# A change to a kernel

A Trainium2 kernel in raw Bass. Each change is traced through the code before it is run; then its result is given, and at the end why.

## The inputs

The reference program's inputs, by name, type and shape:

~~~text
L0_attn_x: float32 [8, 512, 256]
L0_attn_W_attn: float32 [256, 768]
L0_attn_b_attn: float32 [768]
L0_attn_W_proj: float32 [256, 256]
L0_attn_b_proj: float32 [256]
L0_attn_bias_table: float32 [32, 16]
L0_ffn_Wg: float32 [8, 256]
L0_ffn_W1: float32 [8, 512, 256]
L0_ffn_b1: float32 [8, 512]
L0_ffn_A1: float32 [8, 16, 256]
L0_ffn_B1: float32 [8, 512, 16]
L0_ffn_W2: float32 [8, 256, 512]
L0_ffn_b2: float32 [8, 256]
L0_ffn_A2: float32 [8, 16, 512]
L0_ffn_B2: float32 [8, 256, 16]
L0_ffn_W3: float32 [8, 512, 256]
L0_ffn_b3: float32 [8, 512]
L0_ffn_A3: float32 [8, 16, 256]
L0_ffn_B3: float32 [8, 512, 16]
L0_c: float32 [8, 256]
L0_wmod: float32 [256, 1536]
~~~

## The kernel

This version passes the check below. Parts that the changes do not touch are left out, as marked.

~~~python
from contextlib import ExitStack
import numpy as np
import concourse.bass as bass
from concourse import mybir
F32 = mybir.dt.float32
F32R = mybir.dt.float32r
I32 = mybir.dt.int32
U32 = mybir.dt.uint32
ALU = mybir.AluOpType
ACT = mybir.ActivationFunctionType
AX = mybir.AxisListType
P = 128
B, T, C = 8, 512, 256
H = 16
D = C // H
E, R, HID = 8, 16, 512
TT = T // P
KC = C // P
HK = HID // P
HH = H // 2
# ... lines 21 to 24 left out
FT = 256
REGION = B * T + 2 * FT
# ... lines 27 to 30 left out
P_AT = {3: 0, 2: 512, 1: 896, 0: 1152}
TR_AT = {0: (0, 0), 1: (1, 0), 3: (1, 384), 2: (2, 0)}
PT_AT = {0: 0, 1: 512, 3: 896, 2: 1024}
TR_SLOT = [(0, 512), (512, 512), (1024, 256)]
NPROB = 1280
STEPS = H
AUX_PRO = ["hT0", "hT1", "q", "k"]
# ... lines 38 to 55 left out
    before = step_tasks(kind, i, [AUX_MID]) if place else step_tasks(kind, i - 1, [AUX_END])
# ... lines 57 to 60 left out
    pro, first, loop, last = len(AUX_PRO), len(tasks("first")), len(tasks("loop")), len(tasks("last"))
# ... lines 62 to 100 left out
def setup(nc, sem, w_attn, b_qk, b_v, w_proj, b_proj, bias_table, onehot, wg, cT, wmod, mod_d, k):
    with ExitStack() as ctx:
        def sb(name, shape, dt=F32):
            return ctx.enter_context(nc.sbuf_tensor(name, shape, dt))
# ... lines 105 to 108 left out
        bv_col = sb("bv_col", [P, KC])
        wm_rows = sb("wm_rows", [P, KC, 4, C])
        sign = sb("sign", [B, 2, C])
# ... lines 112 to 117 stand in the diff
        mod_ps = ctx.enter_context(nc.psum_tensor("mod_ps", [P, 512], F32))
        row_ps = ctx.enter_context(nc.psum_tensor("row_ps", [P, 2, 512], F32))
# ... lines 120 to 127 stand in the diff
        def _(sp):
            sp.dma_start(table[0:NBUCKET, :], bias_table).then_inc(loaded, 16)
            sp.dma_start(oh_line[:], onehot).then_inc(loaded, 16)
# ... lines 131 to 133 left out
            sp.dma_start(k.bqk[:], b_qk.rearrange("(m p) -> p m", p=P), allow_slow_non_contiguous=True).then_inc(loaded, 16)
            sp.dma_start(bv_col[:], b_v.rearrange("(m p) -> p m", p=P), allow_slow_non_contiguous=True).then_inc(loaded, 16)
# ... lines 136 to 146 left out
        def _(pe):
# ... lines 148 to 153 left out
            for part in range(2):
                for m in range(KC):
                    col = (part * KC + m) * B
                    for kc in range(KC):
                        mm = pe.matmul(mod_ps[:, col:col + B], wmod_cols[:, kc, part * C + m * P:part * C + (m + 1) * P],
                                       k.sc[:, kc, :], start=(kc == 0), stop=(kc == KC - 1))
            mm.then_inc(mod_made, 1)
            for n in range(2):
                for kc in range(KC):
                    mm = pe.matmul(row_ps[0:B, n, :], k.sc[:, kc, :], wm_rows[:, kc, 2 * n:2 * n + 2, :].rearrange("p a n -> p (a n)"),
                                   start=(kc == 0), stop=(kc == KC - 1))
            mm.then_inc(rows_made, 1)
            for kc in range(KC):
                mm = pe.matmul(bv_ps[0:1, 0:C], bv_col[:, kc:kc + 1], k.wp[:, kc, :], start=(kc == 0), stop=(kc == KC - 1))
            mm.then_inc(bv_made, 1)
        @block.scalar
        def _(act):
# ... lines 171 to 173 left out
            nc.scalar.mul(k.bqk[:, 0:KC], k.bqk[:, 0:KC], D ** -0.5).then_inc(scaled, 1)
# ... lines 175 to 178 left out
        def _(dve):
            v = nc.vector
            v.memset(table[NBUCKET:NBUCKET + 1, :], MASKED).then_inc(masked, 1)
# ... lines 182 to 188 stand in the diff
            dve.wait_ge(mod_made, 1)
            v.tensor_copy(k.mod_c[:, 0, :, :], mod_ps[:, 0:KC * B].rearrange("p (k b) -> p k b", k=KC))
            v.tensor_scalar(k.mod_c[:, 1, :, :], mod_ps[:, KC * B:2 * KC * B].rearrange("p (k b) -> p k b", k=KC),
                            1.0, None, ALU.add)
            dve.wait_ge(bv_made, 1)
            v.tensor_tensor(k.bp_row[:], k.bp_row[:], bv_ps[0:1, 0:C], ALU.add).then_inc(bp_step, 1)
            v.memset(k.bp_parts[:].bitcast(F32), 0.0).then_inc(bp_step, 1)
# ... lines 196 to 209 left out
            v.tensor_tensor(mod_g, sign[:], mod_g, ALU.mult).then_inc(g_signed, 1)
            dve.wait_ge(g_signed, 1)
            v.scalar_tensor_tensor(out=mod_g, in0=mod_g, scalar=0.25, in1=sign[:], op0=ALU.max, op1=ALU.mult
                                   ).then_inc(rows_step, 1)
        @block.gpsimd
        def _(pool):
            g = nc.gpsimd
# ... lines 217 to 222 stand in the diff
            g.affine_select(k.before[:], k.ones[:], [[1, P]], ALU.is_gt, 0.0, base=0, channel_multiplier=-1)
class Kept:
    pass
def attention(nc, sem, x, line_d, qk_d, x1_d, rows_d, mod_d, k):
    with ExitStack() as ctx:
        def sb(name, shape, dt=F32):
            return ctx.enter_context(nc.sbuf_tensor(name, shape, dt))
# ... lines 230 to 249 left out
        rows = sb("rows", [P, TT, C + 2])
        h2 = rows[:, :, 0:C]
        x1 = sb("x1", [P, TT, C])
# ... lines 253 to 267 left out
        slot_b = sb("slot_b", [P, 2 * TT], I32)
        s_bank = [ctx.enter_context(nc.psum_tensor(f"s_bank{i}", [P, 512], F32)) for i in range(4)]
        t_bank = [ctx.enter_context(nc.psum_tensor(f"t_bank{i}", [P, 512], F32)) for i in range(2)]
# ... lines 271 to 277 stand in the diff
        aux_ready, aux_free, hi_done = (sem(n) for n in ("aux_ready", "aux_free", "hi_done"))
        stored = [sem(f"stored{i}") for i in range(2)]
        stacked = [sem(f"stacked{i}") for i in range(2)]
        stats_done, mv_done, var_done, rstd_done, normed = (
            [sem(f"{n}{i}") for i in range(2)] for n in ("stats_done", "mv_done", "var_done", "rstd_done", "normed"))
        mod_b_set, x1_done, h2_scaled, h2_done, rows_named, rows_free = (
            sem(n) for n in ("mod_b_set", "x1_done", "h2_scaled", "h2_done", "rows_named", "rows_free"))
# ... lines 285 to 292 left out
        def _(sp):
            def load_x(b):
                sp.dma_start(xin[:], x[b].rearrange("(t p) c -> p t c", p=P)).then_inc(x_in, 16)
            def stack(kind, b, name):
                i, m = (0 if name[0] == "q" else 1), (1 if name[1:] else 0)
                sp.wait_ge(aux_free, turn_of(kind, b, name) + 1)
                d = qk_d[i][m]
                n = nth_part(kind, b, name)
                sp.dma_start(d[0], part_hi[i][:].bitcast(F32)).then_inc(stored[i], 16)
                sp.dma_start(d[1], part_lo[i][:].bitcast(F32)).then_inc(stored[i], 16)
                sp.wait_ge(stored[i], 32 * n)
                for hh in range(2):
                    for blk in range(4):
                        part = blk % 2 if i == 0 else blk // 2
                        rows = slice(64 * hh + D * blk, 64 * hh + D * (blk + 1))
                        src = d[part].rearrange("(r a d) t -> a d r t", a=2, d=D)[hh]
                        dst = (q_st[m][rows, hh:HH:2, :] if i == 0 else k_st[m][rows, :, :]).bitcast(F32)
                        sp.dma_start(dst, src).then_inc(stacked[i], 16)
# ... lines 311 to 318 left out
            def load_bias(g):
# ... lines 320 to 323 left out
                sp.dma_start(k.bias_w[:, heads, :], skewed[:, :, 0:T]).then_inc(bias_in, 16)
            sp.sem_inc(x1_kept, 16)
            load_x(0)
            load_bias(0)
            sp.wait_ge(cleared, 4)
            stack("pro", 0, "q")
# ... lines 330 to 335 stand in the diff
                    load_x(b + 1)
                for i in range(STEPS):
                    if i == 2 and kind != "first":
# ... lines 339 to 347 left out
        def _(pe):
            def task(kind, b, name):
                turn = turn_of(kind, b, name)
# ... lines 351 to 354 left out
                if name[:2] == "hT":
                    kc = int(name[-1])
                    pe.wait_ge(normed[0], bb + 1)
                    for tt in range(TT):
                        mm = pe.transpose(aux[:, tt * P:(tt + 1) * P], xin[:, tt, kc * P:(kc + 1) * P], k.ident[:])
                elif name in ("q", "q1", "k", "k1"):
                    col = (C if name[0] == "k" else 0) + m * P
                    for kc in range(KC):
                        mm = pe.matmul(aux[:, :], k.wa[:, kc, col:col + P], h_t[:, kc, :], start=(kc == 0), stop=(kc == KC - 1))
# ... lines 364 to 697 left out
        def _(pool):
            g = nc.gpsimd
            def normalise(i, n, src, dst):
# ... lines 701 to 708 left out
                for tt in range(TT):
                    ins = g.tensor_scalar(dst[:, tt, :], src[:, tt, :], mv[i][:, tt, 0:1], rstd[i][:, tt:tt + 1],
# ... lines 711 to 714 left out
            def after(kind, b):
# ... lines 716 to 728 left out
                pool.wait_ge(slot_done, p + 1)
                pool.wait_ge(g2_done, p + 1)
                pool.nop(nofuse=True)
# ... lines 732 to 737 stand in the diff
                    g.indirect_dma_start(rows_d, bass.IndirectOffsetOnAxis(ap=slot_b[:, n:n + 1].bitcast(U32), axis=0),
                                         rows[:, n % TT, :], None).then_inc(scattered, 16)
                pool.wait_ge(kept, p + 1)
                pool.wait_ge(scattered, 16 * 2 * TT * (p + 1))
                pool.sem_inc(rows_free, 1)
            pool.sem_inc(rows_free, 1)
# ... lines 744 to 746 left out
            def body(kind, b):
                if kind in ("first", "loop"):
                    pool.wait_ge(aux_free, start_turn(kind, b))
                    pool.nop(nofuse=True)
                    set_mod_b(b + 1)
                    normalise(0, b + 2, xin, xin)
# ... lines 753 to 759 stand in the diff
        raw = [sb(f"raw{i}", [P, 6, HID]) for i in range(2)]
# ... lines 761 to 767 stand in the diff
        second = sb("second", [P, 2])
        names = sb("names", [P, 2, 2])
        goal = sb("goal", [P, 2], I32)
        x_hi = sb("x_hi", [P, KC, FT], F32R)
        x_lo = sb("x_lo", [P, KC, FT], F32R)
        silu = sb("silu", [P, HK, FT])
        g_full = sb("g_full", [P, HK, FT])
# ... lines 775 to 782 stand in the diff
        n_tiles = sb("n_tiles", [P, E], I32)
# ... lines 784 to 800 stand in the diff
            for e in range(E):
                n.append(eng.value_load(n_tiles[0:1, e:e + 1], min_val=1, max_val=B * T // FT))
                base.append(eng.snap(base[-1] + n[-1]))
            return n, base
        block = ctx.enter_context(nc.Block())
# ... lines 806 to 836 stand in the diff
                sp.wait_ge(turned, g + 1)
# ... lines 838 to 950 stand in the diff
            dve.sem_inc(y_read, 1)
# ... lines 952 to 962 stand in the diff
                                ALU.subtract).then_inc(x_split, 1)
# ... lines 964 to 1056 stand in the diff
                act.wait_ge(res_done, b + 1)
# ... lines 1058 to 1068 stand in the diff
            keep(B - 1)
            for i in range(2):
                act.wait_ge(res_kept[i], 16 * (B // 2))
        @block.vector
        def _(dve):
            v = nc.vector
            for b in range(B):
# ... lines 1076 to 1095 stand in the diff
        def sem(name):
            return ctx.enter_context(nc.semaphore(name))
        def sb(inner, name, shape, dt=F32):
            return inner.enter_context(nc.sbuf_tensor(name, shape, dt))
        line_d = dram("line_d", [H, P, LIN + 1])
# ... lines 1101 to 1112 stand in the diff
            k.iota_e = sb(inner, "iota_e", [P, TT, E])
            k.region = sb(inner, "region", [P, TT, E])
            k.neghalf = sb(inner, "neghalf", [P, TT])
# ... lines 1116 to 1118 left out
            k.wg_sb = sb(inner, "wg_sb", [P, KC, E])
            k.bqk = sb(inner, "bqk", [P, 2 * KC])
            k.bp_parts = sb(inner, "bp_parts", [P, C], F32R)
# ... lines 1122 to 1135 stand in the diff
    from concourse import bacc
# ... lines 1137 to 1150 stand in the diff
            for name, a in arrays.items()}
    out = nc.dram_tensor("out_x", [B, T, C], F32, kind="ExternalOutput").ap()
    build(nc, out=out, **args)
    result = run_bass_kernel_spmd(nc, [arrays], core_ids=[0])
    return result.results[0]["out_x"]
~~~

## The check

Each version is built for the chip and then run in the instruction-level simulator with its race detector on. The run must end, and the outputs must be finite and agree with the reference within bounds. A version can fail by a data race, a semaphore race, a deadlock, NaN or inf, wrong values, a read of memory that it has not written, or a refusal by the build. The simulator fills memory that was never written with NaN and refuses most reads of bytes that still belong to an earlier tile.

## Change 1, to the kernel above

~~~diff
--- before.py
+++ after.py
@@ -112,6 +112,7 @@
         mod_rows = sb("mod_rows", [B, 4, C])
         mod_g = mod_rows[:, 0:4:3, :]
         token_i = sb("token_i", [P, TT], I32)
+        pad_i = sb("pad_i", [P, 2, 2], I32)
         iota_i = sb("iota_i", [P, TT, E], I32)
         region_i = sb("region_i", [P, TT, E], I32)
         line_ps = ctx.enter_context(nc.psum_tensor("line_ps", [P, 2, 512], F32))
@@ -120,8 +121,8 @@
         bv_ps = ctx.enter_context(nc.psum_tensor("bv_ps", [P, 512], F32))
         loaded, masked, silu_done, line_made, rows_made, rows_step, rows_kept = (
             sem(n) for n in ("loaded", "masked", "silu_done", "line_made", "rows_made", "rows_step", "rows_kept"))
-        mod_made, bv_made, scaled, ones_set, iotas, bp_step, g_signed = (
-            sem(n) for n in ("mod_made", "bv_made", "scaled", "ones_set", "iotas", "bp_step", "g_signed"))
+        mod_made, bv_made, scaled, ones_set, iotas, bp_step, g_signed, pad_cleared = (
+            sem(n) for n in ("mod_made", "bv_made", "scaled", "ones_set", "iotas", "bp_step", "g_signed", "pad_cleared"))
         block = ctx.enter_context(nc.Block())
         NLOAD = 10 + 4 * KC
         @block.sync
@@ -182,7 +183,11 @@
             v.memset(k.carry[:], 0.0)
             v.memset(k.neghalf[:], -0.5)
             v.memset(k.to_next[:], float(T))
-            dve.wait_ge(iotas, 3)
+            dve.wait_ge(iotas, 4)
+            for n, pad in enumerate((k.padding, k.preset)):
+                v.memset(pad[:], 0.0).then_inc(pad_cleared, 1)
+                dve.wait_ge(pad_cleared, n + 1)
+                v.tensor_copy(pad[:, :, C], pad_i[:, n, :])
             v.tensor_copy(k.token[:], token_i[:])
             v.tensor_copy(k.iota_e[:], iota_i[:])
             v.tensor_copy(k.region[:], region_i[:])
@@ -217,6 +222,7 @@
             g.iota(iota_i[:], [[0, TT], [1, E]], base=0, channel_multiplier=0).then_inc(iotas, 1)
             g.iota(region_i[:], [[0, TT], [REGION, E]], base=0, channel_multiplier=0).then_inc(iotas, 1)
             g.iota(token_i[:], [[P, TT]], base=-T, channel_multiplier=1).then_inc(iotas, 1)
+            g.iota(pad_i[:], [[FT, 2], [P, 2]], base=2 * B * T, channel_multiplier=1).then_inc(iotas, 1)
             g.memset(k.ones[:], 1.0).then_inc(ones_set, 1)
             pool.wait_ge(ones_set, 1)
             g.affine_select(k.ident[:], k.ones[:], [[1, P]], ALU.is_equal, 0.0, base=0, channel_multiplier=-1)
@@ -271,7 +277,8 @@
         y_bank = ctx.enter_context(nc.psum_tensor("y_bank", [P, 512], F32))
         aux = ctx.enter_context(nc.psum_tensor("aux", [P, 512], F32))
         cleared = sem("cleared")
-        x_in, xr_in, x1_kept, scattered, bias_in = (sem(n) for n in ("x_in", "xr_in", "x1_kept", "scattered", "bias_in"))
+        x_in, xr_in, x1_kept, scattered, bias_in, preset_in = (
+            sem(n) for n in ("x_in", "xr_in", "x1_kept", "scattered", "bias_in", "preset_in"))
         lines_out = [sem(f"lines_out{i}") for i in range(4)]
         scored, biased, exped, transposed = (sem(n) for n in ("scored", "biased", "exped", "transposed"))
         pt_dve, pt_act, pv_done, y_copied, y_recip = (sem(n) for n in ("pt_dve", "pt_act", "pv_done", "y_copied", "y_recip"))
@@ -330,6 +337,9 @@
             stack("pro", 0, "k")
             for g in range(1, 4):
                 load_bias(g)
+            for e in range(E):
+                sp.dma_start(rows_d[e * REGION + FT:e * REGION + 2 * FT, :].rearrange("(u p) c -> p u c", p=P), k.preset[:]
+                             ).then_inc(preset_in, 16)
             def body(kind, b):
                 if kind in ("first", "loop"):
                     sp.wait_ge(aux_free, start_turn(kind, b))
@@ -732,6 +742,7 @@
                 g.tensor_copy(rows[:, :, C + 1], idxf[:, 0, :]).then_inc(rows_named, 1)
                 g.tensor_copy(k.gates_all[:, bass.ds(p, 1), :], gates[:].rearrange("p n t -> p (n t)").unsqueeze(1)
                               ).then_inc(kept, 1)
+                pool.wait_ge(preset_in, 16 * E)
                 pool.wait_ge(rows_named, p + 1)
                 pool.nop(nofuse=True)
                 for n in range(2 * TT):
@@ -753,7 +764,7 @@
                 if kind != "first":
                     after(kind, b)
             each_batch(pool, body)
-def experts(nc, sem, w1, w3, w2, a1, a3, a2, lb1, lb3, lb2, b1, b3, b2, rows_d, y_d, k):
+def experts(nc, sem, w_all, a_all, lb_all, b13_all, b2, rows_d, y_d, x1_d, mod_d, k):
     with ExitStack() as ctx:
         def sb(name, shape, dt=F32):
             return ctx.enter_context(nc.sbuf_tensor(name, shape, dt))
@@ -761,7 +772,7 @@
         w_hi = [sb(f"w_hi{i}", [P, 6, HID], F32R) for i in range(2)]
         w_lo = [sb(f"w_lo{i}", [P, 6, HID], F32R) for i in range(2)]
         a_diag = sb("a_diag", [P, E, 2 * C + HID])
-        lb_all = sb("lb_all", [P, 2 * HID + C])
+        lb = sb("lb", [P, 2 * HID + C])
         b13 = sb("b13", [P, 2, E, HK])
         b2_rows = sb("b2_rows", [P, E, C])
         tile_in = sb("tile_in", [P, 2, C + 2])
@@ -775,8 +786,6 @@
         g_hi = sb("g_hi", [P, HK, FT], F32R)
         g_lo = sb("g_lo", [P, HK, FT], F32R)
         y_sb = sb("y_sb", [P, 2, C])
-        padding = sb("padding", [P, 2, C + 2])
-        pad_i = sb("pad_i", [P, 2], I32)
         cnt = sb("cnt", [P, E], I32)
         cnt_up = sb("cnt_up", [P, E], I32)
         cnt_sh = sb("cnt_sh", [P, E], I32)
@@ -784,17 +793,16 @@
         h_bank = [ctx.enter_context(nc.psum_tensor(f"h_bank{i}", [P, 512], F32)) for i in range(4)]
         yb = [ctx.enter_context(nc.psum_tensor(f"yb{i}", [P, 512], F32)) for i in range(2)]
         turn_bank = ctx.enter_context(nc.psum_tensor("turn_bank", [P, 512], F32))
-        cnt_bank = ctx.enter_context(nc.psum_tensor("cnt_bank", [P, 512], F32))
-        pads_named, lora_in, diag_clear, counted, cnt_read, cnt_done, padded = (
-            sem(n) for n in ("pads_named", "lora_in", "diag_clear", "counted", "cnt_read", "cnt_done", "padded"))
+        fold_bank = ctx.enter_context(nc.psum_tensor("fold_bank", [P, 512], F32))
+        cnt_bank = fold_bank
+        biases_in, x1_in, lora_in, diag_clear, counted, cnt_read, cnt_done, padded = (
+            sem(n) for n in ("biases_in", "x1_in", "lora_in", "diag_clear", "counted", "cnt_read", "cnt_done", "padded"))
         raw_in = [sem(f"raw_in{i}") for i in range(2)]
         folded, merged, split_hi, split_done = (sem(n) for n in ("folded", "merged", "split_hi", "split_done"))
         rows_in, turned, x_hi_done, x_split = (sem(n) for n in ("rows_in", "turned", "x_hi_done", "x_split"))
         names_taken, second_done, goal_set = (sem(n) for n in ("names_taken", "second_done", "goal_set"))
         h_ready, silu_ready, h_read, g_hi_done, g_split, y_ready, y_read, y_kept, y_gone = (
             sem(n) for n in ("h_ready", "silu_ready", "h_read", "g_hi_done", "g_split", "y_ready", "y_read", "y_kept", "y_gone"))
-        NRAW = 6
-        NLORA = 6 + 3 * E
         def tile_counts(eng):
             eng.wait_ge(cnt_done, 4)
             n, base = [], [0]
@@ -806,31 +814,18 @@
         @block.sync
         def _(sp):
             def load_weights(e):
-                i = e % 2
-                for kc in range(KC):
-                    sp.dma_start(raw[i][:, kc, :], w1[e, kc * P:(kc + 1) * P, :]).then_inc(raw_in[i], 16)
-                    sp.dma_start(raw[i][:, KC + kc, :], w3[e, kc * P:(kc + 1) * P, :]).then_inc(raw_in[i], 16)
-                for j in range(2):
-                    sp.dma_start(raw[i][:, 4 + j, :].rearrange("p (a c) -> p a c", a=2),
-                                 w2[e, 2 * j * P:2 * (j + 1) * P, :].rearrange("(a p) c -> p a c", p=P)).then_inc(raw_in[i], 16)
+                sp.dma_start(raw[e % 2][:], w_all[e]).then_inc(raw_in[e % 2], 16)
+            def load_low(e):
+                rows = slice(R * e, R * (e + 1))
+                sp.dma_start(a_diag[rows, e, :], a_all[rows, :]).then_inc(lora_in, 16)
             load_weights(0)
-            for n, src in enumerate((b1, b3)):
-                sp.dma_start(b13[:, n, :, :], src.rearrange("e (m p) -> p e m", p=P), allow_slow_non_contiguous=True
-                             ).then_inc(lora_in, 16)
-            sp.dma_start(b2_rows[:], b2.rearrange("e c -> (e c)").partition_broadcast(P).rearrange("p (e c) -> p e c", e=E)
-                         ).then_inc(lora_in, 16)
-            sp.dma_start(lb_all[:, 0:HID], lb1).then_inc(lora_in, 16)
-            sp.dma_start(lb_all[:, HID:2 * HID], lb3).then_inc(lora_in, 16)
-            sp.dma_start(lb_all[:, 2 * HID:2 * HID + C], lb2).then_inc(lora_in, 16)
+            sp.dma_start(lb[:], lb_all).then_inc(lora_in, 16)
             sp.wait_ge(diag_clear, 1)
-            for e in range(E):
-                rows = slice(R * e, R * (e + 1))
-                for src, at, w in ((a1, 0, C), (a3, C, C), (a2, 2 * C, HID)):
-                    sp.dma_start(a_diag[rows, e, at:at + w], src[rows, :]).then_inc(lora_in, 16)
+            load_low(0)
             n, base = tile_counts(sp)
             for e in range(E):
                 last = sp.value_load(cnt[0:1, e:e + 1], min_val=0, max_val=B * T)
-                sp.dma_start(rows_d[bass.ds(last + e * REGION, FT), :].rearrange("(u p) c -> p u c", p=P), padding[:]
+                sp.dma_start(rows_d[bass.ds(last + e * REGION, FT), :].rearrange("(u p) c -> p u c", p=P), k.padding[:]
                              ).then_inc(padded, 16)
             sp.wait_ge(padded, 16 * E)
             def load_rows(first_row, g):
@@ -838,113 +833,140 @@
                 sp.wait_ge(names_taken, g + 1)
                 sp.dma_start(tile_in[:], rows_d[bass.ds(first_row, FT), :].rearrange("(u p) c -> p u c", p=P)
                              ).then_inc(rows_in, 16)
+            load_rows(0, 0)
+            sp.dma_start(b13[:], b13_all).then_inc(biases_in, 16)
+            sp.dma_start(b2_rows[:], b2.rearrange("e c -> (e c)").partition_broadcast(P).rearrange("p (e c) -> p e c", e=E)
+                         ).then_inc(biases_in, 16)
+            load_weights(1)
+            sp.wait_ge(diag_clear, 2)
+            for e in range(1, E):
+                load_low(e)
+            for b in range(B):
+                sp.dma_start(k.x1_all[:, b, :, :], x1_d[b].rearrange("(t p) c -> p t c", p=P)).then_inc(x1_in, 16)
+                sp.dma_start(k.gb_all[:, b, :], mod_d[b:b + 1, 3 * C:4 * C].partition_broadcast(P)).then_inc(x1_in, 16)
             for e in range(E):
-                if e + 1 < E:
-                    if e:
-                        sp.wait_ge(split_done, e)
-                    load_weights(e + 1)
-                with sp.Fori(0, n[e]) as i:
+                if e:
+                    load_rows(e * REGION, base[e])
+                if e + 2 < E:
+                    sp.wait_ge(split_done, e + 1)
+                    load_weights(e + 2)
+                with sp.Fori(1, n[e]) as i:
                     load_rows(i * FT + e * REGION, base[e] + i)
             load_rows(0, base[E])
+            sp.wait_ge(x1_in, 32 * B)
         @block.tensor
         def _(pe):
             pe.matmul(cnt_bank[:, 0:E], k.ones[:], k.carry[:], start=True, stop=True).then_inc(counted, 1)
-            def fold(e):
+            def fold(e, j):
                 if e == 0:
-                    pe.wait_ge(lora_in, 16 * NLORA)
-                if e >= 2:
-                    pe.wait_ge(h_read, 4 * base[e - 1] + 4)
-                for j in range(6):
-                    if j >= 4 or e == 1:
-                        pe.wait_ge(merged, max(6 * e + j - 3, 1) if j >= 4 else 6)
                     bank = h_bank[j % 4]
-                    if j < 4:
-                        mm = pe.matmul(bank[:, :], a_diag[:, e, j * P:(j + 1) * P], lb_all[:, (j // 2) * HID:(j // 2 + 1) * HID],
-                                       start=True, stop=True)
-                    else:
-                        for u in range(2):
-                            mc = 2 * (j - 4) + u
-                            mm = pe.matmul(bank[:, u * C:(u + 1) * C], a_diag[:, e, 2 * C + mc * P:2 * C + (mc + 1) * P],
-                                           lb_all[:, 2 * HID:2 * HID + C], start=True, stop=True)
-                    mm.then_inc(folded, 1)
+                    if j >= 4:
+                        pe.wait_ge(merged, j - 3)
+                else:
+                    bank = fold_bank
+                    pe.wait_ge(merged, 6 * e + j)
+                if j == 0:
+                    pe.wait_ge(lora_in, 16 * (e + 2))
+                if j < 4:
+                    mm = pe.matmul(bank[:, :], a_diag[:, e, j * P:(j + 1) * P], lb[:, (j // 2) * HID:(j // 2 + 1) * HID],
+                                   start=True, stop=True)
+                else:
+                    for u in range(2):
+                        mc = 2 * (j - 4) + u
+                        mm = pe.matmul(bank[:, u * C:(u + 1) * C], a_diag[:, e, 2 * C + mc * P:2 * C + (mc + 1) * P],
+                                       lb[:, 2 * HID:2 * HID + C], start=True, stop=True)
+                mm.then_inc(folded, 1)
             def turn():
                 for u in range(2):
                     for kc in range(KC):
                         mm = pe.transpose(turn_bank[:, kc * FT + u * P:kc * FT + (u + 1) * P],
                                           tile_in[:, u, kc * P:(kc + 1) * P], k.ident[:])
                 mm.then_inc(turned, 1)
+            def tile(e, g, folds):
+                hi, lo = w_hi[e % 2], w_lo[e % 2]
+                pe.wait_ge(x_split, g + 1)
+                for m in range(HK):
+                    pe.wait_ge(h_read, 4 * g + (m + 1))
+                    for which in range(2):
+                        parts = [(kc, w, xs) for kc in range(KC) for w, xs in ((hi, x_hi), (hi, x_lo), (lo, x_hi))]
+                        for q, (kc, w, xs) in enumerate(parts):
+                            mm = pe.matmul(h_bank[m][:, which * FT:(which + 1) * FT], w[:, 2 * which + kc, m * P:(m + 1) * P],
+                                           xs[:, kc, :], start=(q == 0), stop=(q == len(parts) - 1))
+                    mm.then_inc(h_ready, 1)
+                    if folds:
+                        fold(e + 1, m)
+                pe.wait_ge(rows_in, 16 * g + 32)
+                turn()
+                pe.wait_ge(y_read, g + 1)
+                for m in range(HK):
+                    pe.wait_ge(g_split, 4 * g + (m + 1))
+                    for u in range(2):
+                        for q, (gs, w) in enumerate(((g_hi, hi), (g_lo, hi), (g_hi, lo))):
+                            mm = pe.matmul(yb[u][:, 0:C], gs[:, m, u * P:(u + 1) * P],
+                                           w[:, 4 + m // 2, (m % 2) * C:(m % 2 + 1) * C],
+                                           start=(m == 0 and q == 0), stop=(m == HK - 1 and q == 2))
+                    if m == HK - 1:
+                        mm.then_inc(y_ready, 1)
+                    if folds and m % 2 == 1:
+                        fold(e + 1, 4 + m // 2)
             pe.sem_inc(turned, 1)
             pe.sem_inc(y_ready, 1)
             n, base = tile_counts(pe)
-            fold(0)
+            for j in range(6):
+                fold(0, j)
             pe.wait_ge(rows_in, 16)
             turn()
             for e in range(E):
-                if e + 1 < E:
-                    fold(e + 1)
-                    pe.wait_ge(merged, 6 * (e + 2))
                 pe.wait_ge(split_done, e + 1)
-                hi, lo = w_hi[e % 2], w_lo[e % 2]
-                with pe.Fori(0, n[e]) as i:
-                    g = base[e] + i
-                    pe.wait_ge(x_split, g + 1)
-                    for m in range(HK):
-                        pe.wait_ge(h_read, 4 * g + (m + 1))
-                        for which in range(2):
-                            parts = [(kc, w, xs) for kc in range(KC) for w, xs in ((hi, x_hi), (hi, x_lo), (lo, x_hi))]
-                            for q, (kc, w, xs) in enumerate(parts):
-                                mm = pe.matmul(h_bank[m][:, which * FT:(which + 1) * FT], w[:, 2 * which + kc, m * P:(m + 1) * P],
-                                               xs[:, kc, :], start=(q == 0), stop=(q == len(parts) - 1))
-                        mm.then_inc(h_ready, 1)
-                    pe.wait_ge(rows_in, 16 * g + 32)
-                    turn()
-                    pe.wait_ge(y_read, g + 1)
-                    for m in range(HK):
-                        pe.wait_ge(g_split, 4 * g + (m + 1))
-                        for u in range(2):
-                            for q, (gs, w) in enumerate(((g_hi, hi), (g_lo, hi), (g_hi, lo))):
-                                mm = pe.matmul(yb[u][:, 0:C], gs[:, m, u * P:(u + 1) * P],
-                                               w[:, 4 + m // 2, (m % 2) * C:(m % 2 + 1) * C],
-                                               start=(m == 0 and q == 0), stop=(m == HK - 1 and q == 2))
-                    mm.then_inc(y_ready, 1)
+                tile(e, base[e], e + 1 < E)
+                with pe.Fori(1, n[e]) as i:
+                    tile(e, base[e] + i, False)
         @block.scalar
         def _(act):
             n, base = tile_counts(act)
+            def split_high(e, j):
+                act.wait_ge(merged, 6 * e + j + 1)
+                nc.scalar.copy(w_hi[e % 2][:, j, :], raw[e % 2][:, j, :]).then_inc(split_hi, 1)
             def take_high(g):
                 act.wait_ge(turned, g + 2)
                 nc.scalar.copy(x_hi[:], turn_bank[:, :].rearrange("p (k t) -> p k t", k=KC)).then_inc(x_hi_done, 1)
+            def tile(e, g, splits):
+                for m in range(HK + 1):
+                    if m < HK:
+                        act.wait_ge(h_ready, 4 * g + (m + 1))
+                        act.wait_ge(h_read, 4 * g + (m + 1))
+                        nc.scalar.activation(silu[:, m, :], h_bank[m][:, 0:FT], ACT.Silu, bias=b13[:, 0, e, m:m + 1]
+                                             ).then_inc(silu_ready, 1)
+                    if m:
+                        if m == 1:
+                            act.wait_ge(y_ready, g + 1)
+                        act.wait_ge(h_read, 4 * g + (m + 4))
+                        nc.scalar.copy(g_hi[:, m - 1, :], g_full[:, m - 1, :]).then_inc(g_hi_done, 1)
+                        if splits:
+                            split_high(e + 1, m - 1)
+                take_high(g + 1)
+                if splits:
+                    split_high(e + 1, 4)
+                    split_high(e + 1, 5)
+            for j in range(6):
+                split_high(0, j)
             take_high(0)
-            act.wait_ge(lora_in, 16 * NLORA)
+            act.wait_ge(biases_in, 32)
             for e in range(E):
-                with act.Fori(0, n[e]) as i:
-                    g = base[e] + i
-                    for m in range(HK + 1):
-                        if m < HK:
-                            act.wait_ge(h_ready, 4 * g + (m + 1))
-                            act.wait_ge(h_read, 4 * g + (m + 1))
-                            nc.scalar.activation(silu[:, m, :], h_bank[m][:, 0:FT], ACT.Silu, bias=b13[:, 0, e, m:m + 1]
-                                                 ).then_inc(silu_ready, 1)
-                        if m:
-                            if m == 1:
-                                act.wait_ge(y_ready, g + 1)
-                            act.wait_ge(h_read, 4 * g + (m + 4))
-                            nc.scalar.copy(g_hi[:, m - 1, :], g_full[:, m - 1, :]).then_inc(g_hi_done, 1)
-                    take_high(g + 1)
+                tile(e, base[e], e + 1 < E)
+                with act.Fori(1, n[e]) as i:
+                    tile(e, base[e] + i, False)
         @block.vector
         def _(dve):
             v = nc.vector
-            v.memset(padding[:, :, 0:C], 0.0)
-            dve.wait_ge(pads_named, 1)
-            v.tensor_copy(padding[:, :, C], pad_i[:])
-            v.memset(padding[:, :, C + 1], 0.0)
-            v.memset(a_diag[:], 0.0).then_inc(diag_clear, 1)
+            v.memset(a_diag[:, 0, :], 0.0).then_inc(diag_clear, 1)
             dve.wait_ge(counted, 1)
             v.tensor_copy(cnt[:], cnt_bank[:, 0:E])
             v.tensor_scalar(cnt_up[:], cnt_bank[:, 0:E], float(FT - 1), None, ALU.add).then_inc(cnt_done, 1)
             dve.wait_ge(cnt_done, 1)
             v.tensor_scalar(cnt_sh[:], cnt_up[:], FT.bit_length() - 1, None, ALU.logical_shift_right).then_inc(cnt_done, 1)
             dve.wait_ge(cnt_done, 2)
-            v.tensor_scalar(n_tiles[:], cnt_sh[:], 1.0, None, ALU.max).then_inc(cnt_done, 1)
+            v.tensor_scalar(n_tiles[:], cnt_sh[:], 2.0, None, ALU.max).then_inc(cnt_done, 1)
             dve.wait_ge(cnt_done, 3)
             dve.sem_inc(cnt_done, 1)
             dve.sem_inc(h_read, 4)
@@ -952,11 +974,12 @@
             dve.sem_inc(y_gone, 1)
             dve.sem_inc(names_taken, 1)
             n, base = tile_counts(dve)
-            def merge(e):
-                dve.wait_ge(raw_in[e % 2], 16 * NRAW * (e // 2 + 1))
-                for j in range(6):
-                    dve.wait_ge(folded, 6 * e + j + 1)
-                    v.tensor_tensor(raw[e % 2][:, j, :], raw[e % 2][:, j, :], h_bank[j % 4][:, :], ALU.add).then_inc(merged, 1)
+            def merge(e, j):
+                if j == 0:
+                    dve.wait_ge(raw_in[e % 2], 16 * (e // 2 + 1))
+                dve.wait_ge(folded, 6 * e + j + 1)
+                bank = fold_bank if e else h_bank[j % 4]
+                v.tensor_tensor(raw[e % 2][:, j, :], raw[e % 2][:, j, :], bank[:, :], ALU.add).then_inc(merged, 1)
             def take_low(g):
                 dve.wait_ge(x_hi_done, g + 1)
                 v.tensor_tensor(x_lo[:], turn_bank[:, :].rearrange("p (k t) -> p k t", k=KC), x_hi[:].bitcast(F32),
@@ -964,93 +987,92 @@
             def take_names(g):
                 dve.wait_ge(x_hi_done, g + 1)
                 v.tensor_copy(names[:], tile_in[:, :, C:C + 2]).then_inc(names_taken, 1)
-            merge(0)
+            def tile(e, g, merges):
+                for m in range(HK + 1):
+                    if m < HK:
+                        dve.wait_ge(silu_ready, 4 * g + (m + 1))
+                        v.scalar_tensor_tensor(out=g_full[:, m, :], in0=h_bank[m][:, FT:2 * FT], scalar=b13[:, 1, e, m:m + 1],
+                                               in1=silu[:, m, :], op0=ALU.add, op1=ALU.mult).then_inc(h_read, 1)
+                    if m:
+                        dve.wait_ge(g_hi_done, 4 * g + m)
+                        v.tensor_tensor(g_lo[:, m - 1, :], g_full[:, m - 1, :], g_hi[:, m - 1, :].bitcast(F32), ALU.subtract
+                                        ).then_inc(g_split, 1)
+                        if merges:
+                            merge(e + 1, m - 1)
+                dve.wait_ge(y_gone, g + 1)
+                dve.wait_ge(names_taken, g + 2)
+                v.tensor_scalar(second[:], names[:, :, 1], float(e), float(B * T), ALU.not_equal, ALU.mult
+                                ).then_inc(second_done, 1)
+                dve.wait_ge(second_done, g + 1)
+                v.tensor_tensor(goal[:], second[:], names[:, :, 0], ALU.add).then_inc(goal_set, 1)
+                take_low(g + 1)
+                dve.wait_ge(goal_set, g + 1)
+                take_names(g + 1)
+                if merges:
+                    merge(e + 1, 4)
+                dve.wait_ge(y_ready, g + 2)
+                for u in range(2):
+                    ins = v.tensor_tensor(y_sb[:, u, :], yb[u][:, 0:C], b2_rows[:, e, :], ALU.add)
+                ins.then_inc(y_read, 1)
+                if merges:
+                    merge(e + 1, 5)
+            for j in range(6):
+                merge(0, j)
+            for j in range(6):
+                dve.wait_ge(split_hi, j + 1)
+                ins = v.tensor_tensor(w_lo[0][:, j, :], raw[0][:, j, :], w_hi[0][:, j, :].bitcast(F32), ALU.subtract)
+            ins.then_inc(split_done, 1)
             take_low(0)
             take_names(0)
             for e in range(E):
-                if e + 1 < E:
-                    merge(e + 1)
-                with dve.Fori(0, n[e]) as i:
-                    g = base[e] + i
-                    for m in range(HK + 1):
-                        if m < HK:
-                            dve.wait_ge(silu_ready, 4 * g + (m + 1))
-                            v.scalar_tensor_tensor(out=g_full[:, m, :], in0=h_bank[m][:, FT:2 * FT], scalar=b13[:, 1, e, m:m + 1],
-                                                   in1=silu[:, m, :], op0=ALU.add, op1=ALU.mult).then_inc(h_read, 1)
-                        if m:
-                            dve.wait_ge(g_hi_done, 4 * g + m)
-                            v.tensor_tensor(g_lo[:, m - 1, :], g_full[:, m - 1, :], g_hi[:, m - 1, :].bitcast(F32), ALU.subtract
-                                            ).then_inc(g_split, 1)
-                    dve.wait_ge(y_gone, g + 1)
-                    dve.wait_ge(names_taken, g + 2)
-                    v.tensor_scalar(second[:], names[:, :, 1], float(e), float(B * T), ALU.not_equal, ALU.mult
-                                    ).then_inc(second_done, 1)
-                    dve.wait_ge(second_done, g + 1)
-                    v.tensor_tensor(goal[:], second[:], names[:, :, 0], ALU.add).then_inc(goal_set, 1)
-                    take_low(g + 1)
-                    dve.wait_ge(goal_set, g + 1)
-                    take_names(g + 1)
-                    dve.wait_ge(y_ready, g + 2)
-                    for u in range(2):
-                        ins = v.tensor_tensor(y_sb[:, u, :], yb[u][:, 0:C], b2_rows[:, e, :], ALU.add)
-                    ins.then_inc(y_read, 1)
+                tile(e, base[e], e + 1 < E)
+                with dve.Fori(1, n[e]) as i:
+                    tile(e, base[e] + i, False)
         @block.gpsimd
         def _(pool):
             g = nc.gpsimd
-            g.iota(pad_i[:], [[P, 2]], base=2 * B * T, channel_multiplier=1).then_inc(pads_named, 1)
+            g.memset(a_diag[:, 1:E, :], 0.0).then_inc(diag_clear, 1)
             n, base = tile_counts(pool)
-            def split(e):
-                i = e % 2
-                pool.wait_ge(merged, 6 * (e + 1))
-                if e >= 2:
-                    pool.wait_ge(y_ready, base[e - 1] + 1)
-                    pool.nop(nofuse=True)
-                for j in range(6):
-                    ins = g.tensor_copy(w_hi[i][:, j, :], raw[i][:, j, :])
-                ins.then_inc(split_hi, 1)
-                pool.wait_ge(split_hi, e + 1)
-                for j in range(6):
-                    ins = g.tensor_tensor(w_lo[i][:, j, :], raw[i][:, j, :], w_hi[i][:, j, :].bitcast(F32), ALU.subtract)
-                ins.then_inc(split_done, 1)
-            split(0)
+            def scatter(t):
+                pool.wait_ge(goal_set, t + 1)
+                pool.wait_ge(y_read, t + 2)
+                pool.nop(nofuse=True)
+                for u in range(2):
+                    g.indirect_dma_start(y_d, bass.IndirectOffsetOnAxis(ap=goal[:, u:u + 1].bitcast(U32), axis=0),
+                                         y_sb[:, u, :], None).then_inc(y_kept, 16)
+                pool.wait_ge(y_kept, 32 * t + 32)
+                pool.sem_inc(y_gone, 1)
             for e in range(E):
+                scatter(base[e])
                 if e + 1 < E:
-                    split(e + 1)
-                with pool.Fori(0, n[e]) as i:
-                    t = base[e] + i
-                    pool.wait_ge(goal_set, t + 1)
-                    pool.wait_ge(y_read, t + 2)
-                    pool.nop(nofuse=True)
-                    for u in range(2):
-                        g.indirect_dma_start(y_d, bass.IndirectOffsetOnAxis(ap=goal[:, u:u + 1].bitcast(U32), axis=0),
-                                             y_sb[:, u, :], None).then_inc(y_kept, 16)
-                    pool.wait_ge(y_kept, 32 * t + 32)
-                    pool.sem_inc(y_gone, 1)
-def combine(nc, sem, x1_d, y_d, mod_d, out, k):
+                    i = (e + 1) % 2
+                    for j in range(6):
+                        pool.wait_ge(split_hi, 6 * (e + 1) + j + 1)
+                        ins = g.tensor_tensor(w_lo[i][:, j, :], raw[i][:, j, :], w_hi[i][:, j, :].bitcast(F32), ALU.subtract)
+                    ins.then_inc(split_done, 1)
+                with pool.Fori(1, n[e]) as i:
+                    scatter(base[e] + i)
+def combine(nc, sem, y_d, out, k):
     with ExitStack() as ctx:
         def sb(name, shape, dt=F32):
             return ctx.enter_context(nc.sbuf_tensor(name, shape, dt))
-        y12 = [sb(f"y12_{i}", [P, 2, TT, C]) for i in range(2)]
-        gb_row = [sb(f"gb_row{i}", [P, C]) for i in range(2)]
-        x1 = [sb(f"x1_of{i}", [P, TT, C]) for i in range(2)]
+        y12 = [sb(f"y12_{i}", [P, 2, TT, C]) for i in range(4)]
         first = [sb(f"first{i}", [P, TT, C]) for i in range(2)]
         mixed = [sb(f"mixed{i}", [P, TT, C]) for i in range(2)]
         scaled = [sb(f"scaled_mix{i}", [P, TT, C]) for i in range(2)]
         res = [sb(f"res{i}", [P, TT, C]) for i in range(2)]
-        y_in, x1_in, res_kept = ([sem(f"{n}{i}") for i in range(2)] for n in ("y_in", "x1_in", "res_kept"))
+        y_in = [sem(f"y_in{i}") for i in range(4)]
+        res_kept = [sem(f"res_kept{i}") for i in range(2)]
         weighted, mix_done, mix_scaled, res_done = (sem(n) for n in ("weighted", "mix_done", "mix_scaled", "res_done"))
         block = ctx.enter_context(nc.Block())
         @block.sync
         def _(sp):
             for b in range(B):
-                i = b % 2
-                if b >= 2:
-                    sp.wait_ge(res_done, b - 1)
+                if b >= 4:
+                    sp.wait_ge(mix_done, b - 3)
                 for n in range(2):
                     at = n * B * T + b * T
-                    sp.dma_start(y12[i][:, n, :, :], y_d[at:at + T, :].rearrange("(t p) c -> p t c", p=P)).then_inc(y_in[i], 16)
-                sp.dma_start(gb_row[i][:], mod_d[b:b + 1, 3 * C:4 * C].partition_broadcast(P)).then_inc(x1_in[i], 16)
-                sp.dma_start(x1[i][:], x1_d[b].rearrange("(t p) c -> p t c", p=P)).then_inc(x1_in[i], 16)
+                    sp.dma_start(y12[b % 4][:, n, :, :], y_d[at:at + T, :].rearrange("(t p) c -> p t c", p=P)).then_inc(y_in[b % 4], 16)
         @block.scalar
         def _(act):
             def keep(b):
@@ -1058,11 +1080,11 @@
                 act.dma_start(out[b].rearrange("(t p) c -> p t c", p=P), res[b % 2][:]).then_inc(res_kept[b % 2], 16)
             for b in range(B):
                 i = b % 2
-                act.wait_ge(y_in[i], 32 * (b // 2 + 1))
+                act.wait_ge(y_in[b % 4], 32 * (b // 4 + 1))
                 if b >= 2:
                     act.wait_ge(mix_done, b - 1)
                 for tt in range(TT):
-                    ins = nc.scalar.activation(first[i][:, tt, :], y12[i][:, 0, tt, :], ACT.Copy, scale=k.gates_all[:, b, tt:tt + 1])
+                    ins = nc.scalar.activation(first[i][:, tt, :], y12[b % 4][:, 0, tt, :], ACT.Copy, scale=k.gates_all[:, b, tt:tt + 1])
                 ins.then_inc(weighted, 1)
                 if b:
                     keep(b - 1)
@@ -1076,20 +1098,19 @@
                 i = b % 2
                 dve.wait_ge(weighted, b + 1)
                 for tt in range(TT):
-                    ins = v.scalar_tensor_tensor(out=mixed[i][:, tt, :], in0=y12[i][:, 1, tt, :],
+                    ins = v.scalar_tensor_tensor(out=mixed[i][:, tt, :], in0=y12[b % 4][:, 1, tt, :],
                                                  scalar=k.gates_all[:, b, TT + tt:TT + tt + 1], in1=first[i][:, tt, :],
                                                  op0=ALU.mult, op1=ALU.add)
                 ins.then_inc(mix_done, 1)
-                dve.wait_ge(x1_in[i], 32 * (b // 2 + 1))
                 dve.wait_ge(mix_done, b + 1)
-                v.tensor_tensor(scaled[i][:], mixed[i][:], gb_row[i][:].unsqueeze(1).to_broadcast([P, TT, C]), ALU.mult
+                v.tensor_tensor(scaled[i][:], mixed[i][:], k.gb_all[:, b:b + 1, :].to_broadcast([P, TT, C]), ALU.mult
                                 ).then_inc(mix_scaled, 1)
                 if b >= 2:
                     dve.wait_ge(res_kept[i], 16 * (b // 2))
                 dve.wait_ge(mix_scaled, b + 1)
-                v.tensor_tensor(res[i][:], scaled[i][:], x1[i][:], ALU.add).then_inc(res_done, 1)
+                v.tensor_tensor(res[i][:], scaled[i][:], k.x1_all[:, b, :, :], ALU.add).then_inc(res_done, 1)
 def build(nc, x, w_attn, b_qk, b_v, w_proj, b_proj, bias_table, onehot, wg, cT, wmod,
-          w1, w3, w2, a1, a3, a2, lb1, lb3, lb2, b1, b3, b2, out):
+          w_all, a_all, lb_all, b13_all, b2, out):
     with ExitStack() as ctx:
         def dram(name, shape, dt=F32):
             return nc.dram_tensor(name, shape, dt, kind="Internal").ap()
@@ -1101,12 +1122,13 @@
         qk_d = [[dram(f"qk_d{i}{m}", [2, P, T]) for m in range(2)] for i in range(2)]
         x1_d = dram("x1_d", [B, T, C])
         rows_d = dram("rows_d", [E * REGION, C + 2])
-        y_d = dram("y_d", [3 * B * T + FT, C])
+        y_d = dram("y_d", [3 * B * T + 2 * FT, C])
         mod_d = dram("mod_d", [B, 4 * C])
         k = Kept()
         k.ident = sb(ctx, "ident", [P, P])
         k.ones = sb(ctx, "ones", [P, P])
         k.carry = sb(ctx, "carry", [P, E])
+        k.padding = sb(ctx, "padding", [P, 2, C + 2])
         k.gates_all = sb(ctx, "gates_all", [P, B, 2 * TT])
         with ExitStack() as inner:
             k.before = sb(inner, "before", [P, P])
@@ -1122,14 +1144,18 @@
             k.ones_r = sb(inner, "ones_r", [P, P], F32R)
             k.bp_row = sb(inner, "bp_row", [1, C])
             k.sc = sb(inner, "sc", [P, KC, B])
+            k.preset = sb(inner, "preset", [P, 2, C + 2])
             k.line = sb(inner, "line", [H, LIN])
             k.token = sb(inner, "token", [P, TT])
             k.to_next = sb(inner, "to_next", [P, TT])
             k.mod_c = sb(inner, "mod_c", [P, 2, KC, B])
             setup(nc, sem, w_attn, b_qk, b_v, w_proj, b_proj, bias_table, onehot, wg, cT, wmod, mod_d, k)
             attention(nc, sem, x, line_d, qk_d, x1_d, rows_d, mod_d, k)
-        experts(nc, sem, w1, w3, w2, a1, a3, a2, lb1, lb3, lb2, b1, b3, b2, rows_d, y_d, k)
-        combine(nc, sem, x1_d, y_d, mod_d, out, k)
+        with ExitStack() as inner:
+            k.x1_all = sb(inner, "x1_all", [P, B, TT, C])
+            k.gb_all = sb(inner, "gb_all", [P, B, C])
+            experts(nc, sem, w_all, a_all, lb_all, b13_all, b2, rows_d, y_d, x1_d, mod_d, k)
+            combine(nc, sem, y_d, out, k)
 def kernel(L0_attn_x, L0_attn_W_attn, L0_attn_b_attn, L0_attn_W_proj, L0_attn_b_proj, L0_attn_bias_table,
            L0_ffn_Wg, L0_ffn_W1, L0_ffn_b1, L0_ffn_A1, L0_ffn_B1, L0_ffn_W2, L0_ffn_b2, L0_ffn_A2, L0_ffn_B2,
            L0_ffn_W3, L0_ffn_b3, L0_ffn_A3, L0_ffn_B3, L0_c, L0_wmod):
@@ -1137,14 +1163,17 @@
     from concourse.bass_utils import run_bass_kernel_spmd
     def t(a, *axes):
         return np.transpose(np.asarray(a), axes)
+    w_in = np.stack([t(L0_ffn_W1, 0, 2, 1), t(L0_ffn_W3, 0, 2, 1)], 1).reshape(E, 2 * KC, P, HID)
+    w_out = t(L0_ffn_W2, 0, 2, 1).reshape(E, 2, 2, P, C).transpose(0, 1, 3, 2, 4).reshape(E, 2, P, 2 * C)
+    w_all = np.concatenate([w_in, w_out], 1).transpose(0, 2, 1, 3)
+    a_all = np.concatenate([np.reshape(a, (E * R, -1)) for a in (L0_ffn_A1, L0_ffn_A3, L0_ffn_A2)], 1)
+    lb_all = np.concatenate([t(a, 0, 2, 1).reshape(E * R, -1) for a in (L0_ffn_B1, L0_ffn_B3, L0_ffn_B2)], 1)
+    b13_all = np.stack([L0_ffn_b1, L0_ffn_b3]).reshape(2, E, HK, P).transpose(3, 0, 1, 2)
     arrays = dict(
         x=L0_attn_x, w_attn=L0_attn_W_attn, b_qk=L0_attn_b_attn[:2 * C], b_v=L0_attn_b_attn[2 * C:],
         w_proj=L0_attn_W_proj, b_proj=L0_attn_b_proj, bias_table=L0_attn_bias_table, onehot=constants(),
         wg=t(L0_ffn_Wg, 1, 0), cT=t(L0_c, 1, 0), wmod=L0_wmod,
-        w1=t(L0_ffn_W1, 0, 2, 1), w3=t(L0_ffn_W3, 0, 2, 1), w2=t(L0_ffn_W2, 0, 2, 1),
-        a1=np.reshape(L0_ffn_A1, (E * R, C)), a3=np.reshape(L0_ffn_A3, (E * R, C)), a2=np.reshape(L0_ffn_A2, (E * R, HID)),
-        lb1=t(L0_ffn_B1, 0, 2, 1).reshape(E * R, HID), lb3=t(L0_ffn_B3, 0, 2, 1).reshape(E * R, HID),
-        lb2=t(L0_ffn_B2, 0, 2, 1).reshape(E * R, C), b1=L0_ffn_b1, b3=L0_ffn_b3, b2=L0_ffn_b2)
+        w_all=w_all, a_all=a_all, lb_all=lb_all, b13_all=b13_all, b2=L0_ffn_b2)
     arrays = {f"in_{name}": np.ascontiguousarray(a) for name, a in arrays.items()}
     nc = bacc.Bacc("TRN2", target_bir_lowering=False, num_devices=1)
     args = {name[3:]: nc.dram_tensor(name, a.shape, mybir.dt.from_np(a.dtype), kind="ExternalInput").ap()
~~~

### Trace

1. Hunks in order.
   - Setup: `pad_i` [P,2,2], semaphore `pad_cleared`, `iotas` wait 3→4, DVE fills `k.padding` and `k.preset`, fourth iota.
   - Attention: `preset_in`; SP writes rows FT..2FT of each region of `rows_d`; Pool waits 16*E before scattering.
   - Experts, storage: packed inputs `w_all`, `a_all`, `lb_all`, `b13_all`; `lb`; `fold_bank` aliased as `cnt_bank`; `biases_in`, `x1_in`.
   - Experts, SP: one weight DMA per expert, `load_low(e)`, first tile peeled, loads of `k.x1_all` and `k.gb_all`.
   - Experts, PE/ACT/DVE/Pool: fold, merge and split interleaved into the peeled tile; `n_tiles` at least 2; `diag_clear` raised by DVE and by Pool; high split on ACT.
   - Combine: four `y12` slots with `y_in[4]`; x1 and gate rows already resident.
   - Build and host: `y_d` one FT longer, new `k` tensors, packed arrays.

2. Padding tiles. Is `pad_i` written before its read? `dve.wait_ge(iotas, 4)` needs all four Pool iotas, which raise the semaphore by 1 each. Each memset raises `pad_cleared` and `dve.wait_ge(pad_cleared, n + 1)` sits before the column copy, so the overwrite on the same engine is ordered. Shapes are [P,2] on both sides. Names are 8192+128u+p for padding and 8448+128u+p for the preset.

3. Does a minimum of two tiles read unwritten rows? With cnt=0, padding covers 0..255 and the preset 256..511. With cnt=100, padding covers 100..355 and the preset the rest of tile 1. The names in that tile are distinct: padding positions 156..255, then preset positions 100..255. The highest goal is 8192+511+4096 = 12799, and `y_d` has 12288+512 = 12800 rows. The reads and the scatter stay in bounds.

4. Preset against the row scatter: `pool.wait_ge(preset_in, 16 * E)` is the full total of eight DMAs, 128, so no partial count is trusted. This closes.

5. Host packing. `w_in` is (8,4,128,512) with index 2*which+kc, as `w[:, 2 * which + kc, ...]` reads it. `w_out` becomes (8,2,128,512) with halves a=0,1, as `w[:, 4 + m // 2, (m % 2) * C:...]` reads it. `a_all` is 256+256+512 = 1024 wide, and `lb_all` 512+512+256 = 1280. `b13_all` is (128,2,8,4). All match their tiles.

6. Space in experts, bytes per partition: persistent 3376, `x1_all` plus `gb_all` 40960, raw/w_hi/w_lo 73728, `a_diag` 32768, `lb` 5120, `b2_rows` 8192, tile buffers and small items about 25000. The total is about 189000 against about 212992. PSUM is 4+2+1+1 = 8 banks. Setup and attention grow by little more than 4 KiB; their totals cannot be formed because lines are left out.

7. Fold, merge and split. fold(0,4) waits `merged` 1 before reusing h_bank[0]. fold(1,0) waits `merged` 6, fold(1,1) waits 7, so `fold_bank` is rewritten only after each merge read it. DVE reads the counts from the same bank before its merges. Does ACT overwrite `w_hi[1]` while PE still reads it for the expert before? For e=2, split_high(3,0) follows `h_ready` of tile base[2], and PE completes matmuls in order, so expert 1's reads are over. The Pool low split follows `split_hi`. This closes.

8. Does the interleaving deadlock? In tile 0, PE fold(1,m) needs merge(1,m-1), which DVE issues after g_lo m-1. That follows h_ready m, raised before the fold. ACT take_high(1) needs `turned` 2, and PE turns after fold(1,3), whose merge(1,2) is earlier in DVE order. fold(1,5) needs merge 4, which DVE issues before its `y_ready` wait. SP issues `load_weights(1)` and all `load_low` before waiting on `split_done` 1, and loads row tile 1 afterwards. No cycle appears.

9. `diag_clear`. The writes and increments are:
   - DVE: `v.memset(a_diag[:, 0, :], 0.0).then_inc(diag_clear, 1)`
   - Pool: `g.memset(a_diag[:, 1:E, :], 0.0).then_inc(diag_clear, 1)`

   SP then does `sp.wait_ge(diag_clear, 1)` and `load_low(0)`, which writes `a_diag[0:16, 0, :]`. Which increment meets the wait for 1? Neither memset waits on anything from the other engine. The Trainium skill's overview says that engines run in parallel and synchronise only through semaphores. If Pool's increment is first, the value is 1 while DVE may still be clearing slice 0, and the DMA's 16 rows can be zeroed after they land. DVE clears 1024 elements and Pool 7168, so DVE normally finishes first, but no line demands it. The wait for 1 can be met by either of two unordered increments. Only the later wait for 2 is a full total. The replaced code had a single increment here.

10. `lora_in`. SP issues `lb` (+16) and low(0) (+16), then after `diag_clear` 2 low(1)..low(7) back to back, +16 each. PE waits `pe.wait_ge(lora_in, 16 * (e + 2))`: 32 for e=0, 48 for e=1, 144 for e=7. Does 48 mean that low(1) landed? The seven low DMAs are in flight together on one semaphore. The Trainium skill's DMA page states that when two in-flight DMAs share a semaphore, completions of the later one can fill the count of the earlier, and that completion is not FIFO per issuing engine. No line holds low(2) until low(1) completes. At e=1 the value 48 can include increments of low(2), so fold(1,0) may read `a_diag[16:32, 1, :]` early. e=7, at the total 144, is sound. The removed code waited for `16 * NLORA`, the full total. For e=0 the `padded` DMAs, the first row load and the bias loads are issued in between low(0) and low(1).

11. The other shared counts. `biases_in` 32 and `x1_in` 256 are totals. `raw_in[i]` has its next load behind `split_done`. `rows_in` has its next load behind `names_taken`. Combine gives each of its four slots a semaphore, and a slot is reloaded after `mix_done` b-3; that DVE read follows ACT's `weighted`. These close.

12. Weighing. Data packing, bounds, banks and progress hold up. What stands out is in the semaphores: `diag_clear` at 1 has two unordered producers, and `lora_in` has partial waits over DMAs in flight together. The `diag_clear` wait comes first in the experts block, and its ambiguity is present on every schedule. The resulting memory overlap occurs only on unlikely timings; as the wait comes first, the ambiguous wait itself is the likeliest report. A semaphore race is forecast. A pass remains possible if the detector judges only the increments actually observed.

Verdict before the run: it fails with a semaphore race (chance of passing: 15 in 100).

### Result

The version failed with a semaphore race.

~~~text
SemaphoreRace: SP (I-4672) waits for semaphore $177 diag_clear >= 1, which can be met by Pool (I-8984) (incremented it to 1) and also by DVE (I-8019) (incremented it to 2): on hardware the wait may pass after either.
~~~

## Trying a fix

Step 9 found it: SP's wait for $177 diag_clear >= 1 accepts Pool's increment (I-8984) as readily as DVE's (I-8019), though only DVE clears slice 0. Each memset needs its own semaphore. Step 10's partial `lora_in` counts are the same slip and are mended too.

~~~diff
--- before.py
+++ after.py
@@ -798,4 +798,5 @@
         biases_in, x1_in, lora_in, diag_clear, counted, cnt_read, cnt_done, padded = (
             sem(n) for n in ("biases_in", "x1_in", "lora_in", "diag_clear", "counted", "cnt_read", "cnt_done", "padded"))
+        low_in, rest_clear = (sem(n) for n in ("low_in", "rest_clear"))
         raw_in = [sem(f"raw_in{i}") for i in range(2)]
         folded, merged, split_hi, split_done = (sem(n) for n in ("folded", "merged", "split_hi", "split_done"))
@@ -818,5 +819,5 @@
             def load_low(e):
                 rows = slice(R * e, R * (e + 1))
-                sp.dma_start(a_diag[rows, e, :], a_all[rows, :]).then_inc(lora_in, 16)
+                sp.dma_start(a_diag[rows, e, :], a_all[rows, :]).then_inc(low_in if e else lora_in, 16)
             load_weights(0)
             sp.dma_start(lb[:], lb_all).then_inc(lora_in, 16)
@@ -839,5 +840,5 @@
                          ).then_inc(biases_in, 16)
             load_weights(1)
-            sp.wait_ge(diag_clear, 2)
+            sp.wait_ge(rest_clear, 1)
             for e in range(1, E):
                 load_low(e)
@@ -867,5 +868,8 @@
                     pe.wait_ge(merged, 6 * e + j)
                 if j == 0:
-                    pe.wait_ge(lora_in, 16 * (e + 2))
+                    if e == 0:
+                        pe.wait_ge(lora_in, 32)
+                    else:
+                        pe.wait_ge(low_in, 16 * (E - 1))
                 if j < 4:
                     mm = pe.matmul(bank[:, :], a_diag[:, e, j * P:(j + 1) * P], lb[:, (j // 2) * HID:(j // 2 + 1) * HID],
@@ -1032,5 +1036,5 @@
         def _(pool):
             g = nc.gpsimd
-            g.memset(a_diag[:, 1:E, :], 0.0).then_inc(diag_clear, 1)
+            g.memset(a_diag[:, 1:E, :], 0.0).then_inc(rest_clear, 1)
             n, base = tile_counts(pool)
             def scatter(t):
~~~

Each clear now has one producer and one semaphore. `lora_in` ends at 32, from `lb` and low(0), and `low_in` at 112, from the seven later DMAs, so every wait takes a full total. SP issues all seven before anything that depends on PE's expert-1 folds, so no new cycle appears. Two more semaphores should fit. A further fault in the interleaved split, or in left-out lines, remains the main risk. Chance of passing: 82 in 100.

The patched version passed the check.

The run confirms that the check accepts both mends together; neither was tested alone, and the patched version was not run on a chip. By the code the patch cures the fault and keeps the staged clear, giving up some overlap: expert 1's first fold now waits for all seven later low-rank loads, where low(1) alone would do. No further place to mend shows in the printed lines.

## Why change 1 failed

The rule is that of a wait for at least a count: an increment that it does not count, but that could meet it in place of a counted one, is safe only if ordered after the wait or after the counted increments. In the run either increment could meet the wait, Pool's or DVE's, and neither was ordered after the other or after the wait. Before the change one DVE memset cleared all of `a_diag`. A chip is exposed too: its engines order only through semaphores, so expert 0's low-rank rows could be zeroed after landing. The run did not show that damage.

The trace in hindsight. The forecast was right by the right cause. Step 9 decided it, by asking which increment meets the wait for 1.

Step 9 is false in "DVE normally finishes first": in the run Pool's increment came first, although Pool clears 7168 elements per partition against 1024. Step 12's "only on unlikely timings" loses its ground with it.

Step 10's second fault is not in the message, but its sums hold: 16 + 16 + 7*16 = 144, and the wait at e=1 was 48. The patched version mends it together with the first, so no run shows whether the check would have reported it alone.

Step 8 is false in "ACT take_high(1) needs `turned` 2": `act.wait_ge(turned, g + 2)` with g = 1 waits for 3, which is the initial `pe.sem_inc(turned, 1)`, the turn before the expert loop and the turn in tile 0. Its conclusion stands, since PE makes that turn after fold(1,3), as the step says.

To carry over. When a clear is divided between two engines and the waiter is released in stages, check, for every wait below the semaphore's total, that each increment it does not count is ordered after the wait or after the increments it counts. Do the same for staged waits over DMAs in flight together on one semaphore, where only the full total shows that all have landed.
